# Double-buffering the rotary and norm scratch of the q/k front end, with the Vector and GpSimd unit schedule reordered around it

A Trainium2 kernel in raw Bass, reviewed for correctness before it was run.

## The reference

~~~python
import numpy as np
import jax
import jax.numpy as jnp
def _softmax(x, axis=-1):
    return jax.nn.softmax(x, axis=axis)
def _gelu(x):
    return jax.nn.gelu(x, approximate=True)
def _silu(x):
    return jax.nn.silu(x)
def _sigmoid(x):
    return jax.nn.sigmoid(x)
def _layernorm(x, axis=-1, eps=1e-05):
    m = jnp.mean(x, axis=axis, keepdims=True)
    v = jnp.var(x, axis=axis, keepdims=True)
    return (x - m) / jnp.sqrt(v + eps)
def _scatter_add(tgt, idx, src, axis=0):
    return tgt.at[idx].add(src)
def _segment_sum(src, seg, n):
    return jax.ops.segment_sum(src, seg, n)
kernel_name = 'mk_macaron_d1_jaxref_r8_287038'
def setup_inputs(seed: int=0):
    np.random.seed(seed)
    _w = jnp.asarray
    def _L0_attn_setup():
        import jax, jax.numpy as jnp
        import numpy as np
        N_HEADS = 1
        LATENT_DIM = 128
        SCALE = 1.0 / float(np.sqrt(LATENT_DIM * N_HEADS))
        key = jax.random.key(seed)
        kx, kq, ko = jax.random.split(key, 3)
        B, S, D = (4, 512, 128)
        x = jax.random.normal(kx, (B, S, D), dtype=jnp.float32)
        w_qkv = jax.random.normal(kq, (3 * N_HEADS * (LATENT_DIM // N_HEADS), D), dtype=jnp.float32) * 0.02
        w_o = jax.random.normal(ko, (LATENT_DIM, N_HEADS * (LATENT_DIM // N_HEADS)), dtype=jnp.float32) * 0.02
        return {'x': x, 'w_qkv': w_qkv, 'w_o': w_o}
    _L0_attn_in = _L0_attn_setup()
    def _L0_ffn_setup():
        import jax, jax.numpy as jnp
        import numpy as np
        DIM = 128
        DEPTH = 6
        HEADS = 16
        DIM_HEAD = 64
        WINDOW = 32
        INNER = HEADS * DIM_HEAD
        DIM_INNER = int(DIM * 4 * 2 / 3)
        QK_SCALE = 8.0
        def shift_tokens(t):
            a, s = jnp.split(t, 2, -1)
            s = jnp.pad(s, ((0, 0), (1, 0), (0, 0)))[:, :-1]
            return jnp.concatenate([a, s], -1)
        def l2norm(t):
            return t / jnp.maximum(jnp.linalg.norm(t, axis=-1, keepdims=True), 1e-12)
        def rotate_half(x):
            x1, x2 = jnp.split(x, 2, -1)
            return jnp.concatenate([-x2, x1], -1)
        def rotary_tables(n):
            half = jnp.arange(0, DIM_HEAD, 2, dtype=jnp.float32)
            inv_freq = 1.0 / 10000.0 ** (half / DIM_HEAD)
            t = jnp.arange(n, dtype=jnp.float32)
            freqs = t[:, None] * inv_freq[None, :]
            freqs = jnp.concatenate([freqs, freqs], -1)
            base_scale = (half + 0.4 * DIM_HEAD) / (1.4 * DIM_HEAD)
            power = (t - n // 2) / (WINDOW // 2)
            scale = base_scale[None, :] ** power[:, None]
            scale = jnp.concatenate([scale, scale], -1)
            return (freqs, scale)
        def local_attention(q, k, v):
            b, h, n, d = q.shape
            w = WINDOW
            nw = n // w
            bq = q.reshape(b, h, nw, w, d)
            bk = k.reshape(b, h, nw, w, d)
            bv = v.reshape(b, h, nw, w, d)
            def look(t):
                p = jnp.pad(t, ((0, 0), (0, 0), (1, 0), (0, 0), (0, 0)))
                return jnp.concatenate([p[:, :, :nw], p[:, :, 1:]], axis=3)
            bk2, bv2 = (look(bk), look(bv))
            seq = jnp.arange(n).reshape(nw, w)
            seq_p = jnp.pad(seq, ((1, 0), (0, 0)), constant_values=-1)
            jt = jnp.concatenate([seq_p[:nw], seq_p[1:]], axis=1)
            it = seq[:, :, None]
            jb = jt[:, None, :]
            mask = (it < jb) | (it > jb + w) | (jb == -1)
            sim = jnp.einsum('bhwie,bhwje->bhwij', bq, bk2) * QK_SCALE
            sim = jnp.where(mask, -jnp.finfo(sim.dtype).max, sim)
            attn = jax.nn.softmax(sim, -1)
            out = jnp.einsum('bhwij,bhwje->bhwie', attn, bv2)
            return out.reshape(b, h, n, d)
        def attn_layer(x, Wqkv, qs, ksc, Wo):
            b, n, _ = x.shape
            qkv = x @ Wqkv
            q, k, v = jnp.split(qkv, 3, -1)
            sh = lambda t: t.reshape(b, n, HEADS, DIM_HEAD).transpose(0, 2, 1, 3)
            q, k, v = (sh(q), sh(k), sh(v))
            q = l2norm(q) * qs
            k = l2norm(k) * ksc
            freqs, scale = rotary_tables(n)
            cos, sin = (jnp.cos(freqs), jnp.sin(freqs))
            q = q * cos * scale + rotate_half(q) * sin * scale
            inv = 1.0 / scale
            k = k * cos * inv + rotate_half(k) * sin * inv
            out = local_attention(q, k, v)
            out = out.transpose(0, 2, 1, 3).reshape(b, n, INNER)
            return out @ Wo
        def ffn_layer(x, g, bln, W1, b1, W2, b2):
            mu = x.mean(-1, keepdims=True)
            var = ((x - mu) ** 2).mean(-1, keepdims=True)
            xn = (x - mu) / jnp.sqrt(var + 1e-05) * g + bln
            hg = xn @ W1 + b1
            a, gate = jnp.split(hg, 2, -1)
            return a * jax.nn.gelu(gate, approximate=False) @ W2 + b2
        key = jax.random.key(seed)
        ks = jax.random.split(key, 8)
        B, N = (2, 256)
        init = lambda k, shape: jax.random.normal(k, shape, jnp.float32) * 0.02
        return {'x': jax.random.normal(ks[0], (B, N, DIM), jnp.float32), 'Wqkv': init(ks[1], (DEPTH, DIM, 3 * INNER)), 'q_scale': jnp.ones((DEPTH, DIM_HEAD), jnp.float32), 'k_scale': jnp.ones((DEPTH, DIM_HEAD), jnp.float32), 'Wo': init(ks[2], (DEPTH, INNER, DIM)), 'ln_g': jnp.ones((DEPTH, DIM), jnp.float32), 'ln_b': jnp.zeros((DEPTH, DIM), jnp.float32), 'W1': init(ks[3], (DEPTH, DIM, 2 * DIM_INNER)), 'b1': jnp.zeros((DEPTH, 2 * DIM_INNER), jnp.float32), 'W2': init(ks[4], (DEPTH, DIM_INNER, DIM)), 'b2': jnp.zeros((DEPTH, DIM), jnp.float32)}
    _L0_ffn_in = _L0_ffn_setup()
    _d = {'L0_attn_x': _L0_attn_in['x'], 'L0_attn_w_qkv': _L0_attn_in['w_qkv'], 'L0_attn_w_o': _L0_attn_in['w_o'], 'L0_ffn_Wqkv': _L0_ffn_in['Wqkv'], 'L0_ffn_q_scale': _L0_ffn_in['q_scale'], 'L0_ffn_k_scale': _L0_ffn_in['k_scale'], 'L0_ffn_Wo': _L0_ffn_in['Wo'], 'L0_ffn_ln_g': _L0_ffn_in['ln_g'], 'L0_ffn_ln_b': _L0_ffn_in['ln_b'], 'L0_ffn_W1': _L0_ffn_in['W1'], 'L0_ffn_b1': _L0_ffn_in['b1'], 'L0_ffn_W2': _L0_ffn_in['W2'], 'L0_ffn_b2': _L0_ffn_in['b2']}
    _x0 = _d['L0_attn_x']
    _d['L0_attn_x'] = jax.random.normal(jax.random.fold_in(jax.random.key(seed), 1), (4, 512, 128), dtype=_x0.dtype)
    del _x0
    return _d
def reference(L0_attn_x, L0_attn_w_qkv, L0_attn_w_o, L0_ffn_Wqkv, L0_ffn_q_scale, L0_ffn_k_scale, L0_ffn_Wo, L0_ffn_ln_g, L0_ffn_ln_b, L0_ffn_W1, L0_ffn_b1, L0_ffn_W2, L0_ffn_b2):
    def _L0_attn_ref(x, w_qkv, w_o):
        import jax, jax.numpy as jnp
        import numpy as np
        N_HEADS = 1
        LATENT_DIM = 128
        SCALE = 1.0 / float(np.sqrt(LATENT_DIM * N_HEADS))
        B, S, _ = x.shape
        qkv = jnp.einsum('bsd,fd->bsf', x, w_qkv)
        qkv = qkv.reshape(B, S, N_HEADS, 3 * LATENT_DIM).transpose(0, 2, 1, 3)
        q, k, v = jnp.split(qkv, 3, axis=-1)
        attn_logits = jnp.einsum('bhqd,bhkd->bhqk', q, k) * SCALE
        attention = jax.nn.softmax(attn_logits, axis=1)
        values = jnp.einsum('bhqk,bhkd->bhqd', attention, v)
        values = values.transpose(0, 2, 1, 3).reshape(B, S, N_HEADS * LATENT_DIM)
        return jnp.einsum('bsf,of->bso', values, w_o)
    def _L0_ffn_ref(x, Wqkv, q_scale, k_scale, Wo, ln_g, ln_b, W1, b1, W2, b2):
        import jax, jax.numpy as jnp
        import numpy as np
        DIM = 128
        DEPTH = 6
        HEADS = 16
        DIM_HEAD = 64
        WINDOW = 32
        INNER = HEADS * DIM_HEAD
        DIM_INNER = int(DIM * 4 * 2 / 3)
        QK_SCALE = 8.0
        def shift_tokens(t):
            a, s = jnp.split(t, 2, -1)
            s = jnp.pad(s, ((0, 0), (1, 0), (0, 0)))[:, :-1]
            return jnp.concatenate([a, s], -1)
        def l2norm(t):
            return t / jnp.maximum(jnp.linalg.norm(t, axis=-1, keepdims=True), 1e-12)
        def rotate_half(x):
            x1, x2 = jnp.split(x, 2, -1)
            return jnp.concatenate([-x2, x1], -1)
        def rotary_tables(n):
            half = jnp.arange(0, DIM_HEAD, 2, dtype=jnp.float32)
            inv_freq = 1.0 / 10000.0 ** (half / DIM_HEAD)
            t = jnp.arange(n, dtype=jnp.float32)
            freqs = t[:, None] * inv_freq[None, :]
            freqs = jnp.concatenate([freqs, freqs], -1)
            base_scale = (half + 0.4 * DIM_HEAD) / (1.4 * DIM_HEAD)
            power = (t - n // 2) / (WINDOW // 2)
            scale = base_scale[None, :] ** power[:, None]
            scale = jnp.concatenate([scale, scale], -1)
            return (freqs, scale)
        def local_attention(q, k, v):
            b, h, n, d = q.shape
            w = WINDOW
            nw = n // w
            bq = q.reshape(b, h, nw, w, d)
            bk = k.reshape(b, h, nw, w, d)
            bv = v.reshape(b, h, nw, w, d)
            def look(t):
                p = jnp.pad(t, ((0, 0), (0, 0), (1, 0), (0, 0), (0, 0)))
                return jnp.concatenate([p[:, :, :nw], p[:, :, 1:]], axis=3)
            bk2, bv2 = (look(bk), look(bv))
            seq = jnp.arange(n).reshape(nw, w)
            seq_p = jnp.pad(seq, ((1, 0), (0, 0)), constant_values=-1)
            jt = jnp.concatenate([seq_p[:nw], seq_p[1:]], axis=1)
            it = seq[:, :, None]
            jb = jt[:, None, :]
            mask = (it < jb) | (it > jb + w) | (jb == -1)
            sim = jnp.einsum('bhwie,bhwje->bhwij', bq, bk2) * QK_SCALE
            sim = jnp.where(mask, -jnp.finfo(sim.dtype).max, sim)
            attn = jax.nn.softmax(sim, -1)
            out = jnp.einsum('bhwij,bhwje->bhwie', attn, bv2)
            return out.reshape(b, h, n, d)
        def attn_layer(x, Wqkv, qs, ksc, Wo):
            b, n, _ = x.shape
            qkv = x @ Wqkv
            q, k, v = jnp.split(qkv, 3, -1)
            sh = lambda t: t.reshape(b, n, HEADS, DIM_HEAD).transpose(0, 2, 1, 3)
            q, k, v = (sh(q), sh(k), sh(v))
            q = l2norm(q) * qs
            k = l2norm(k) * ksc
            freqs, scale = rotary_tables(n)
            cos, sin = (jnp.cos(freqs), jnp.sin(freqs))
            q = q * cos * scale + rotate_half(q) * sin * scale
            inv = 1.0 / scale
            k = k * cos * inv + rotate_half(k) * sin * inv
            out = local_attention(q, k, v)
            out = out.transpose(0, 2, 1, 3).reshape(b, n, INNER)
            return out @ Wo
        def ffn_layer(x, g, bln, W1, b1, W2, b2):
            mu = x.mean(-1, keepdims=True)
            var = ((x - mu) ** 2).mean(-1, keepdims=True)
            xn = (x - mu) / jnp.sqrt(var + 1e-05) * g + bln
            hg = xn @ W1 + b1
            a, gate = jnp.split(hg, 2, -1)
            return a * jax.nn.gelu(gate, approximate=False) @ W2 + b2
        for i in range(DEPTH):
            x = attn_layer(shift_tokens(x), Wqkv[i], q_scale[i], k_scale[i], Wo[i]) + x
            x = ffn_layer(shift_tokens(x), ln_g[i], ln_b[i], W1[i], b1[i], W2[i], b2[i]) + x
        return x
    x = L0_attn_x
    x = x + 0.5 * _L0_ffn_ref(_layernorm(x, axis=-1), L0_ffn_Wqkv, L0_ffn_q_scale, L0_ffn_k_scale, L0_ffn_Wo, L0_ffn_ln_g, L0_ffn_ln_b, L0_ffn_W1, L0_ffn_b1, L0_ffn_W2, L0_ffn_b2)
    x = x + _L0_attn_ref(_layernorm(x, axis=-1), L0_attn_w_qkv, L0_attn_w_o)
    x = x + 0.5 * _L0_ffn_ref(_layernorm(x, axis=-1), L0_ffn_Wqkv, L0_ffn_q_scale, L0_ffn_k_scale, L0_ffn_Wo, L0_ffn_ln_g, L0_ffn_ln_b, L0_ffn_W1, L0_ffn_b1, L0_ffn_W2, L0_ffn_b2)
    return x
_drawn_inputs = setup_inputs
def setup_inputs(seed=0):
    import zlib
    import numpy as np
    out = dict(_drawn_inputs(seed))
    spreads = {'L0_ffn_q_scale': (1.0, 0.6),
     'L0_ffn_k_scale': (1.0, 0.6),
     'L0_ffn_ln_g': (1.0, 0.6),
     'L0_ffn_ln_b': (0.0, 0.8),
     'L0_ffn_b1': (0.0, 0.415),
     'L0_ffn_b2': (0.0, 0.1)}
    factors = {'L0_ffn_W1': 3.544}
    for name, (base, spread) in spreads.items():
        noise = np.random.default_rng([zlib.crc32(name.encode()), seed]).standard_normal(out[name].shape)
        drawn = base * np.exp(spread * noise) if base else spread * noise
        out[name] = jnp.asarray(drawn.astype(out[name].dtype))
    for name, factor in factors.items():
        out[name] = (out[name] * factor).astype(out[name].dtype)
    return out
~~~

## The kernel before

This version passed the check below.

Parts that the change does not touch are left out, as marked.

~~~python
from contextlib import ExitStack
import concourse.bass as bass
import numpy as np
from concourse import mybir
F32 = mybir.dt.float32
BF16 = mybir.dt.bfloat16
ALU = mybir.AluOpType
ACT = mybir.ActivationFunctionType
AX_X = mybir.AxisListType.X
P = 128
SEQS, SEQ = 4, 512
TILES = SEQS * SEQ // P
TPS = SEQ // P
DEPTH = 6
HEADS, DH = 16, 64
INNER = HEADS * DH
HALF = INNER // 2
UH = HEADS // 2
PAIRS = UH // 2
WIN = 32
WPT = P // WIN
KEYS = 2 * WIN
HID = int(P * 4 * 2 / 3)
CHUNKS = [(c, min(P, HID - c)) for c in range(0, HID, P)]
NCH = len(CHUNKS)
SP1 = SEQ + 1
UNITS = 2 * TILES
QK_SCALE = 8.0
DV = DH + 1
NORM_FLOOR = 1e-24
EPS = 1e-5
MASKED = -1e30
ONE, DMA_ONE = 1, 16
TWO = 2
LN_PASS = 4 + 4 * DEPTH + 4
def rotary_base():
    half = np.arange(0, DH, 2, dtype=np.float32)
    inv_freq = (1.0 / np.float32(10000.0) ** (half / np.float32(DH))).astype(np.float32)
    t = np.arange(SEQ, dtype=np.float32)
    freqs = t[:, None] * inv_freq[None, :]
    freqs = np.concatenate([freqs, freqs], -1)
    base = (half + 0.4 * DH) / (1.4 * DH)
    power = (t - SEQ // 2) / (WIN // 2)
    scale = base[None, :].astype(np.float64) ** power[:, None]
    scale = np.concatenate([scale, scale], -1)
    cos, sin = np.cos(freqs.astype(np.float64)), np.sin(freqs.astype(np.float64))
    sign = np.where(np.arange(DH) < DH // 2, 1.0, -1.0)
    out = np.empty((2, 2, SEQ, DH))
    for qk, s in enumerate((scale, 1.0 / scale)):
        out[0, qk] = cos * s
        out[1, qk] = sin * s * sign
    out = out.reshape(2, 2, TPS, P, DH).transpose(3, 2, 0, 1, 4)
    return np.ascontiguousarray(out.astype(np.float32))
# ... lines 54 to 61 left out
def build(nc, x, w_qkv, w_o, Wqkv, Wo, W1, W2, scales_dram, vecs_dram, rot_dram, mask_dram, ident_dram, out):
    ctx = ExitStack()
    with ctx:
        def sb(name, shape, dt=F32):
            return ctx.enter_context(nc.sbuf_tensor(name, shape, dt))
        def sem(name):
            return ctx.enter_context(nc.semaphore(name))
        ident = sb("ident", [P, P])
        ident16 = sb("ident16", [P, P], BF16)
        mean_mat = sb("mean_mat", [P, P])
        minus_half = sb("minus_half", [P, UH * 2])
        mask = sb("mask", [P, TILES, 2 * KEYS], BF16)
        rot_base = sb("rot_base", [P, TPS * 2, 2, DH])
        rot = sb("rot", [P, TPS, 2, 2, DH])
        scales = sb("scales", [P, DEPTH, 2, DH])
        vecs = sb("vecs", [P, DEPTH, 3 + 2 * NCH])
        vec = sb("vec", [P, 3 + 2 * NCH])
        wqkv = sb("wqkv", [P, 3 * INNER])
        wo = sb("wo", [P, 2, PAIRS // 2, 2, P])
        w1 = sb("w1", [P, 2 * HID])
        w2 = sb("w2", [P, NCH, P])
        xtok = sb("xtok", [P, TILES, P])
        x0 = sb("x0", [P, SEQS, SEQ])
        xa = sb("xa", [P, SEQS, SP1])
        xb = sb("xb", [P, SEQS, SP1])
        xs_qk = sb("xs_qk", [P, P])
        xs_v = sb("xs_v", [P, P])
        sq = sb("sq", [P, 2, UH, DH])
        rot_c = sb("rot_c", [P, 2, UH, DH])
        rot_s = sb("rot_s", [P, 2, UH, DH])
        rot_sum = sb("rot_sum", [P, 2, UH, DH])
        qkn = [sb(f"qkn{h}", [P, 2, UH, DH]) for h in range(2)]
        ss = sb("ss", [P, 2 * UH])
        ssc = sb("ssc", [P, 2 * UH])
        rn = sb("rn", [P, 2 * UH])
        qbd = [sb(f"qbd{h}", [P, PAIRS, WPT, 2, WIN]) for h in range(2)]
        kt = [sb(f"kt{h}", [P, PAIRS, WIN + P]) for h in range(2)]
        vn = [sb(f"vn{h}", [P, UH, DV]) for h in range(2)]
        vs = [sb(f"vs{h}", [P, UH, DV]) for h in range(2)]
        vtail = [sb(f"vtail{h}", [P, UH, DV]) for h in range(2)]
        dif = [sb(f"dif{h}", [P, PAIRS * 2, KEYS]) for h in range(2)]
        prob = [sb(f"prob{h}", [P, PAIRS * 2, KEYS]) for h in range(2)]
        row_max = [sb(f"row_max{h}", [P, PAIRS * 2]) for h in range(2)]
        rden = sb("rden", [P, 2, PAIRS])
        pt = [sb(f"pt{h}", [P, PAIRS, P]) for h in range(2)]
        on = [sb(f"on{h}", [P, 2, PAIRS, DH]) for h in range(2)]
        ot = [sb(f"ot{h}", [P, 2, PAIRS // 2, 2, 2, WIN]) for h in range(2)]
        fs = [sb(f"fs{s}", [P, SEQ]) for s in range(SEQS)]
        fd = [sb(f"fd{s}", [P, SEQ]) for s in range(SEQS)]
        fsq = [sb(f"fsq{s}", [P, SEQ]) for s in range(SEQS)]
        fn = [sb(f"fn{s}", [P, SEQ]) for s in range(SEQS)]
        var = sb("var", [P, SEQS, TPS])
        rstd = sb("rstd", [P, SEQS, TPS])
        gate = [sb(f"gate{i}", [P, SEQ]) for i in range(2)]
        hid = [sb(f"hid{i}", [P, SEQ]) for i in range(NCH)]
# ... lines 117 to 122 left out
        ps = [ctx.enter_context(nc.psum_tensor(f"bank{i}", [P, 512], F32)) for i in range(3, 8)]
        qk_ps = ctx.enter_context(nc.psum_tensor("qk_ps", [P, 2, 512], F32))
        v_ps = ctx.enter_context(nc.psum_tensor("v_ps", [P, 512], F32))
# ... lines 126 to 144 left out
        sq_ready = sem("sq_ready")
        rot_parts = sem("rot_parts")
        rot_added = sem("rot_added")
        ss_raw = sem("ss_raw")
        ss_ready = sem("ss_ready")
        rn_ready = sem("rn_ready")
        qkn_ready = sem("qkn_ready")
        qt_ready = sem("qt_ready")
        ktp_ready = sem("ktp_ready")
# ... lines 154 to 157 left out
        max_ready = sem("max_ready")
        dif_ready = sem("dif_ready")
        prob_ready = sem("prob_ready")
        rden_ready = sem("rden_ready")
# ... lines 162 to 167 left out
        o_ready = sem("o_ready")
        on_ready = sem("on_ready")
        otp_ready = sem("otp_ready")
        ot_ready = sem("ot_ready")
        y_ready = sem("y_ready")
        y_added = sem("y_added")
        xa_ready = sem("xa_ready")
        x0_ready = sem("x0_ready")
# ... lines 176 to 210 left out
        def _(sp):
            for released in (*vs_in, *vtail_in):
                sp.sem_inc(released, DMA_ONE)
            sp.dma_start(xtok[:, :, :], x.rearrange("(n p) d -> p n d", p=P)).then_inc(x_in, 16)
            sp.dma_start(ident[:, :], ident_dram).then_inc(consts_in, 16)
            sp.dma_start(rot_base[:, :, :, :], rot_dram).then_inc(consts_in, 16)
            sp.dma_start(mask[:, :, :], mask_dram).then_inc(consts_in, 16)
            sp.dma_start(scales[:, :, :, :], scales_dram.unsqueeze(0).to_broadcast([P, DEPTH, 2, DH])).then_inc(vecs_in, 16)
            sp.dma_start(vecs[:, :, :], vecs_dram).then_inc(vecs_in, 16)
            sp.dma_start(wqkv_rows[:, :], w_qkv[2 * P:3 * P, :]).then_inc(mid_w_in, 16)
            sp.dma_start(wo_rows[:, :], w_o).then_inc(mid_w_in, 16)
            def shift_values(U, TG, h):
                sp.wait_ge(o_ready, U - 1 + TWO)
                sp.wait_ge(vtail_in[h], TG * 16 + DMA_ONE)
                sp.dma_start(vs[h][0:WIN, :, :], vtail[h][0:WIN, :, :]).then_inc(vhead_in[h], 16)
# ... lines 226 to 229 left out
            for p in range(2):
                with sp.Fori(0, DEPTH) as l:
                    g = l + p * DEPTH
                    sp.wait_ge(y_ready, g * UNITS + ONE)
                    sp.wait_ge(consts_ready, 1)
                    for part in range(3):
                        sp.dma_start(wqkv[:, part * INNER:(part + 1) * INNER],
                                     Wqkv[bass.ds(l, 1), :, part * INNER:(part + 1) * INNER]
                                     .rearrange("a p n -> p (a n)")).then_inc(wqkv_in, 16)
                    sp.dma_start(wo[:, :, :, :, :].rearrange("p c g b n -> p (c g b n)"),
                                 Wo[bass.ds(l, 1), :, :].rearrange("a p n -> p (a n)")).then_inc(wo_in, 16)
                    sp.wait_ge(fy_ready, g * SEQS + ONE)
                    sp.wait_ge(consts_ready, 1)
                    sp.dma_start(w1[:, :], W1[bass.ds(l, 1), :, :].rearrange("a p n -> p (a n)")).then_inc(w1_in, 16)
                    for j, (c, n) in enumerate(CHUNKS):
                        sp.dma_start(w2[0:n, j, :], W2[bass.ds(l, 1), c:c + n, :].rearrange("a p n -> p (a n)")
                                     ).then_inc(w2_in, 16)
                    with sp.Fori(0, TILES) as t:
                        for h in range(2):
                            shift_values(g * UNITS + 2 * t + h, g * TILES + t, h)
                        sp.wait_ge(consts_ready, 1)
            sp.wait_ge(tx_ready, 2 * SEQS)
            sp.wait_ge(x0_ready, 5 * SEQS)
            sp.dma_start(out.rearrange("(n p) d -> p n d", p=P), xtok[:, :, :]).then_inc(out_done, 16)
            sp.wait_ge(out_done, 16)
        @block.gpsimd
        def _(pool):
            for released in (rot_added, rn_ready):
                pool.sem_inc(released, ONE)
            for h in range(2):
                nc.gpsimd.memset(vtail[h][:, :, :], 0.0).then_inc(zeros_ready, 1)
                nc.gpsimd.memset(qbd[h][:, :, :, :, :], 0.0).then_inc(zeros_ready, 1)
                nc.gpsimd.memset(kt[h][:, :, :], 0.0).then_inc(zeros_ready, 1)
            for h in range(2):
                nc.gpsimd.memset(vn[h][:, :, DH:DV], 1.0).then_inc(zeros_ready, 1)
            nc.gpsimd.memset(mean_mat[:, :], 1.0 / P).then_inc(zeros_ready, 1)
            nc.gpsimd.memset(minus_half[:, :], -0.5).then_inc(zeros_ready, 1)
            nc.gpsimd.memset(xa[:, :, :], 0.0).then_inc(zeros_ready, 1)
            nc.gpsimd.memset(xb[:, :, :], 0.0).then_inc(zeros_ready, 1)
            pool.wait_ge(zeros_ready, 12)
            def inverse_std(n, s):
                pool.wait_ge(var_ready, n + 1)
                nc.gpsimd.tensor_tensor(rstd[:, s, :], var[:, s, :], minus_half[:, 0:TPS], ALU.pow).then_inc(rstd_ready, 1)
            def front(U):
                pool.wait_ge(rot_parts, U + 1 + ONE)
                pool.wait_ge(qkn_ready, U + ONE)
                nc.gpsimd.tensor_tensor(rot_sum[:, :, :, :], rot_c[:, :, :, :], rot_s[:, :, :, :], ALU.add
                                        ).then_inc(rot_added, 1)
                pool.wait_ge(ss_ready, U + 1)
                nc.gpsimd.tensor_tensor(rn[:, :], ssc[:, :], minus_half[:, :], ALU.pow).then_inc(rn_ready, 1)
            for p in range(2):
                for s in range(SEQS):
                    inverse_std(first_ln(p) + s, s)
                with pool.Fori(0, DEPTH) as l:
                    g = l + p * DEPTH
                    front(g * UNITS)
                    front(g * UNITS + 1)
                    def step(t, h, qk, v, mid, back1, back2):
                        if qk:
                            front(g * UNITS + 2 * t + h + 2)
                    over_units(pool, step)
                    for s in range(SEQS):
                        inverse_std(first_ln(p) + SEQS + SEQS * l + s, s)
                if p == 0:
                    for s in range(SEQS):
                        inverse_std(first_ln(1) - SEQS + s, s)
        @block.scalar
        def _(act):
            for released in (vn_ready, qbd_ready, kt_ready, ot_ready):
                act.sem_inc(released, ONE)
            act.wait_ge(consts_in, 48)
            act.wait_ge(zeros_ready, 12)
            nc.scalar.activation(ident16[:, :], ident[:, :], ACT.Copy).then_inc(consts_ready, 1)
            for s in range(SEQS):
                act.wait_ge(tx_ready, s + 1)
                nc.scalar.activation(x0[:, s, :], banks[s], ACT.Copy).then_inc(x0_ready, 1)
            def ln_squares(n, s):
                act.wait_ge(fd_ready, n + 1)
                nc.scalar.activation(fsq[s][:, :], fd[s][:, :], ACT.Square).then_inc(fsq_ready, 1)
            def macaron_ln(n0):
# ... lines 310 to 317 left out
            def squares(U):
                act.wait_ge(qk_ready, U + 1)
                act.wait_ge(ss_raw, U + ONE)
                nc.scalar.activation(sq[:, :, :, :].rearrange("p a h d -> p (a h d)"),
                                     qk_ps[:, :, :].rearrange("p a n -> p (a n)"), ACT.Square).then_inc(sq_ready, 1)
# ... lines 323 to 340 left out
            def exps(U, h):
                act.wait_ge(dif_ready, U + 1 + ONE)
                nc.scalar.activation(prob[h][:, :, :], dif[h][:, :, :], ACT.Exp, scale=QK_SCALE).then_inc(prob_ready, 1)
            for p in range(2):
                macaron_ln(first_ln(p))
                with act.Fori(0, DEPTH) as l:
# ... lines 347 to 349 left out
                    stage(0, xs_v, xs_v_ready)
                    squares(g * UNITS)
                    squares(g * UNITS + 1)
                    values(g * UNITS, g * TILES, 0)
                    def step(t, h, qk, v, mid, back1, back2):
                        U = g * UNITS + 2 * t + h
                        if qk and h == 0:
                            stage(t + 1, xs_qk, xs_qk_ready)
                        if mid:
                            heads_major(U, h)
                        if qk:
                            squares(U + 2)
                        if back1:
                            act.wait_ge(ptp_ready, U)
                            nc.scalar.activation(pt[1 - h][:, :, :].rearrange("p a n -> p (a n)"), tr0[:, :],
                                                 ACT.Copy).then_inc(pt_ready, 1)
                        if back2:
                            act.wait_ge(otp_ready, U - 1)
                            nc.scalar.activation(ot[h][:, :, :, :, :, :].rearrange("p a b c d q -> p (a b c d q)"),
# ... lines 369 to 378 left out
                    for s in range(SEQS):
                        act.wait_ge(y_added, g * UNITS + UNITS // SEQS * (s + 1) + ONE)
                        nc.scalar.activation(fs[s][0:DH, :], xb[0:DH, s, 1:SP1], ACT.Copy)
                        nc.scalar.activation(fs[s][DH:P, :], xb[DH:P, s, 0:SEQ], ACT.Copy).then_inc(fs_ready, 1)
# ... lines 383 to 390 left out
                        for j, (c, m) in enumerate(CHUNKS):
                            i = s * NCH + j
                            act.wait_ge(gated_ps, g * SEQS * NCH + i + 1)
                            if i >= 2:
                                act.wait_ge(hid_ready, g * SEQS * NCH + i - 1)
                            nc.scalar.activation(gate[i % 2][0:m, :], banks[2 * (i % 2) + 1][0:m, :], ACT.Gelu,
                                                 bias=vec[0:m, 3 + NCH + j:4 + NCH + j]).then_inc(gate_ready, 1)
                if p == 0:
                    macaron_ln(first_ln(1) - SEQS)
                    act.wait_ge(tw_ready, 1)
                    nc.scalar.activation(wvT[:, :], banks[0][:, 0:P], ACT.Copy)
                    nc.scalar.activation(woT[:, :], banks[0][:, P:2 * P], ACT.Copy).then_inc(tw_out, 1)
                    act.wait_ge(vsum_ps, 1)
                    nc.scalar.activation(vsum[:, :], banks[1][:, 0:SEQS], ACT.Copy).then_inc(vsum_ready, 1)
            for s in range(SEQS):
                act.wait_ge(tx_ready, SEQS + s + 1)
                nc.scalar.activation(xtok[:, s * TPS:(s + 1) * TPS, :].rearrange("p n d -> p (n d)"), banks[s],
                                     ACT.Copy).then_inc(x0_ready, 1)
        @block.vector
        def _(dve):
            for released in (qkn_ready, ss_raw, y_added, rot_parts, dif_ready, on_ready):
                dve.sem_inc(released, ONE)
            dve.wait_ge(vecs_in, 32)
            dve.wait_ge(consts_ready, 1)
            dve.wait_ge(zeros_ready, 12)
            def centre(n, s, src):
                dve.wait_ge(mean_ready, n + 1)
                nc.vector.tensor_tensor(fd[s][:, :], src, banks[s % 2], ALU.subtract).then_inc(fd_ready, 1)
            def ln_variance(n, s):
                dve.wait_ge(varp_ready, n + 1)
                nc.vector.tensor_scalar(var[:, s, :], banks[2 + s % 2][:, 0:TPS], EPS, None, ALU.add).then_inc(var_ready, 1)
            def macaron_ln(n0):
                for s in range(SEQS):
                    centre(n0 + s, s, x0[:, s, :])
                for s in range(SEQS):
                    ln_variance(n0 + s, s)
                for s in range(SEQS):
                    dve.wait_ge(rb_ready, n0 + s + 1)
                    nc.vector.tensor_tensor(xa[:, s, 1:SP1], fd[s][:, :], banks[4 + s % 2], ALU.mult).then_inc(xa_ready, 1)
            def rotate(U, t):
                dve.wait_ge(rot_added, U + ONE)
                tt = t % TPS
                src = qk_ps[:, :, :].rearrange("p a (h d) -> p a h d", d=DH)
                tab = rot[:, :, :, :, :].rearrange("p t c a d -> p (t c a d)")
                def part(c, lo, n):
                    v = tab[:, bass.ds(tt * (4 * DH) + c * 2 * DH, 2 * DH)].rearrange("p (a d) -> p a d", a=2)
                    return v[:, :, lo:lo + n].unsqueeze(2).to_broadcast([P, 2, UH, n])
                nc.vector.tensor_tensor(rot_c[:, :, :, :], src, part(0, 0, DH), ALU.mult)
                H2 = DH // 2
                for lo in (0, H2):
                    to = H2 - lo
                    last = nc.vector.tensor_tensor(rot_s[:, :, :, to:to + H2], src[:, :, :, lo:lo + H2],
                                                   part(1, lo, H2), ALU.mult)
                last.then_inc(rot_parts, 1)
            def square_sums(U):
                dve.wait_ge(sq_ready, U + 1)
                nc.vector.tensor_reduce(ss[:, :], sq[:, :, :, :].rearrange("p a h d -> p (a h) d"), AX_X, ALU.add
                                        ).then_inc(ss_raw, 1)
                dve.wait_ge(ss_raw, U + 1 + ONE)
                dve.wait_ge(rn_ready, U + ONE)
                nc.vector.tensor_scalar(ssc[:, :], ss[:, :], NORM_FLOOR, None, ALU.max).then_inc(ss_ready, 1)
            def normalise(U, h):
                dve.wait_ge(rot_added, U + 1 + ONE)
                dve.wait_ge(rn_ready, U + 1 + ONE)
                nc.vector.tensor_tensor(qkn[h][:, :, :, :].rearrange("p a h d -> p (a h) d"),
                                        rot_sum[:, :, :, :].rearrange("p a h d -> p (a h) d"),
                                        rn[:, :].unsqueeze(2).to_broadcast([P, 2 * UH, DH]), ALU.mult
                                        ).then_inc(qkn_ready, 1)
            def softmax_front(U, h):
                dve.wait_ge(s_ready, U + 1)
                sc = s_ps[:, :].rearrange("p (a k) -> p a k", k=KEYS)
                nc.vector.tensor_reduce(row_max[h][:, :], sc, AX_X, ALU.max).then_inc(max_ready, 1)
                dve.wait_ge(max_ready, U + 1)
                nc.vector.tensor_tensor(dif[h][:, :, :], sc, row_max[h][:, :].unsqueeze(2)
                                        .to_broadcast([P, 2 * PAIRS, KEYS]), ALU.subtract).then_inc(dif_ready, 1)
            def output_norm(U, h):
                dve.wait_ge(o_ready, U + 1 + TWO)
                o = [x[:, 0:PAIRS * DV].rearrange("p (a d) -> p a d", d=DV) for x in (o0_ps, o1_ps)]
                for gg in range(2):
                    last = nc.vector.reciprocal(rden[:, gg, :].unsqueeze(2), o[gg][:, :, DH:DV])
                last.then_inc(rden_ready, 1)
                dve.wait_ge(rden_ready, U + 1)
                for gg in range(2):
                    last = nc.vector.tensor_tensor(on[h][:, gg, :, :], o[gg][:, :, 0:DH],
                                                   rden[:, gg, :].unsqueeze(2).to_broadcast([P, PAIRS, DH]), ALU.mult)
                last.then_inc(on_ready, 1)
            def add_output(U, t, h):
                dve.wait_ge(y_ready, U + 1 + ONE)
                dve.wait_ge(y_added, U + ONE)
                at = (t // TPS) * SP1 + (t % TPS) * P + 1
                base = (xb if h else xa)[:, :, :].rearrange("p s n -> p (s n)")
                to = xb[:, :, :].rearrange("p s n -> p (s n)")
                nc.vector.tensor_tensor(to[:, bass.ds(at, P)], v_ps[:, 0:P], base[:, bass.ds(at, P)], ALU.add
                                        ).then_inc(y_added, 1)
            for p in range(2):
                if p == 0:
                    dve.wait_ge(x0_ready, SEQS)
                macaron_ln(first_ln(p))
                with dve.Fori(0, DEPTH) as l:
                    g = l + p * DEPTH
                    dve.wait_ge(xa_ready, first_ln(p) + SEQS + SEQS * l)
                    sc = scales[:, :, :, :].rearrange("p l a d -> p (l a d)")[:, bass.ds(l * (2 * DH), 2 * DH)]
                    nc.vector.tensor_tensor(rot[:, :, :, :, :].rearrange("p t c a d -> p (t c) (a d)"),
                                            rot_base[:, :, :, :].rearrange("p t a d -> p t (a d)"),
                                            sc.unsqueeze(1).to_broadcast([P, 2 * TPS, 2 * DH]), ALU.mult
                                            ).then_inc(rot_ready, 1)
                    NV = 3 + 2 * NCH
                    nc.vector.tensor_copy(vec[:, :], vecs[:, :, :].rearrange("p l v -> p (l v)")[:, bass.ds(l * NV, NV)]
                                          ).then_inc(vec_ready, 1)
                    dve.wait_ge(rot_ready, g + 1)
                    square_sums(g * UNITS)
                    rotate(g * UNITS, 0)
                    normalise(g * UNITS, 0)
                    square_sums(g * UNITS + 1)
                    rotate(g * UNITS + 1, 0)
                    def step(t, h, qk, v, mid, back1, back2):
                        U = g * UNITS + 2 * t + h
                        if v:
                            normalise(U + 1, 1 - h)
                        if qk:
                            square_sums(U + 2)
                            rotate(U + 2, t + 1)
                        if mid:
                            softmax_front(U, h)
                        if back2:
                            add_output(U - 2, t - 1, h)
                        if back1:
                            output_norm(U - 1, 1 - h)
                    over_units(dve, step)
                    n0 = first_ln(p) + SEQS + SEQS * l
                    for s in range(SEQS):
                        centre(n0 + s, s, fs[s][:, :])
                    for s in range(SEQS):
                        ln_variance(n0 + s, s)
                    for s in range(SEQS):
                        dve.wait_ge(rb_ready, n0 + s + 1)
                        dve.wait_ge(fsq_ready, n0 + s + 1)
                        nc.vector.tensor_tensor(fd[s][:, :], fd[s][:, :], banks[4 + s % 2], ALU.mult).then_inc(fn_raw, 1)
                    for s in range(SEQS):
                        for j, (c, m) in enumerate(CHUNKS):
                            i = s * NCH + j
                            dve.wait_ge(gate_ready, g * SEQS * NCH + i + 1)
                            nc.vector.scalar_tensor_tensor(
                                hid[j][0:m, :], banks[2 * (i % 2)][0:m, :], vec[0:m, 3 + j:4 + j], gate[i % 2][0:m, :],
                                ALU.add, ALU.mult).then_inc(hid_ready, 1)
                        dve.wait_ge(fy_ready, g * SEQS + s + 1 + ONE)
                        nc.vector.scalar_tensor_tensor(
                            xa[:, s, 1:SP1], banks[6 + s % 2], vec[:, 2:3], xb[:, s, 1:SP1], ALU.add, ALU.add
                        ).then_inc(xa_ready, 1)
                dve.wait_ge(xa_ready, first_ln(p) + SEQS + SEQS * DEPTH)
                for s in range(SEQS):
                    nc.vector.scalar_tensor_tensor(x0[:, s, :], xa[:, s, 1:SP1], 0.5, x0[:, s, :], ALU.mult, ALU.add
                                                   ).then_inc(x0_ready, 1)
                if p == 0:
                    dve.wait_ge(x0_ready, 2 * SEQS)
                    macaron_ln(first_ln(1) - SEQS)
                    dve.wait_ge(xa_ready, first_ln(1))
                    nc.vector.tensor_reduce(hsum[:, :], xa[:, :, 1:SP1], AX_X, ALU.add).then_inc(hsum_ready, 1)
                    dve.wait_ge(ymid_ps, 1)
                    nc.vector.tensor_tensor(x0[:, :, :], x0[:, :, :],
                                            banks[2][:, 0:SEQS].unsqueeze(2).to_broadcast([P, SEQS, SEQ]), ALU.add
                                            ).then_inc(x0_ready, SEQS)
                    dve.wait_ge(x0_ready, 3 * SEQS)
        @block.tensor
        def _(pe):
            for released in (y_ready, fy_ready):
                pe.sem_inc(released, ONE)
            pe.sem_inc(o_ready, TWO)
            pe.wait_ge(consts_in, 48)
            pe.wait_ge(x_in, 16)
            pe.wait_ge(mid_w_in, 32)
            for s in range(SEQS):
                for j in range(TPS):
                    last = nc.tensor.transpose(banks[s][:, j * P:(j + 1) * P], xtok[:, s * TPS + j, :], ident[:, :])
                last.then_inc(tx_ready, 1)
            def ln_mean(n, s, src):
                if s >= 2:
                    pe.wait_ge(fd_ready, n - 1)
                nc.tensor.matmul(banks[s % 2], mean_mat[:, :], src, start=True, stop=True).then_inc(mean_ready, 1)
            def ln_var(n, s):
                pe.wait_ge(fsq_ready, n + 1)
# ... lines 572 to 577 left out
            def ln_spread(n, s, used, k):
# ... lines 579 to 581 left out
                for c in range(TPS):
                    last = nc.tensor.matmul(banks[4 + s % 2][:, c * P:(c + 1) * P],
                                            rstd[:, s, c:c + 1].to_broadcast([P, P]), ident[:, :], start=True, stop=True)
                last.then_inc(rb_ready, 1)
            def macaron_ln(n0):
                for s in range(SEQS):
                    ln_mean(n0 + s, s, x0[:, s, :])
                for s in range(SEQS):
                    ln_var(n0 + s, s)
                for s in range(SEQS):
                    ln_spread(n0 + s, s, xa_ready, n0 + s)
            def project(xs, h, part):
                dst = (qk_ps[:, 0, :], qk_ps[:, 1, :], v_ps[:, :])[part]
                return nc.tensor.matmul(dst, xs[:, :], wqkv[:, part * INNER + h * HALF:part * INNER + (h + 1) * HALF],
                                        start=True, stop=True)
            def project_qk(U, TG, h):
                pe.wait_ge(xs_qk_ready, TG + 1)
                pe.wait_ge(rot_parts, U + ONE)
                project(xs_qk, h, 0)
                project(xs_qk, h, 1).then_inc(qk_ready, 1)
            def project_v(U, TG, h, Y):
                pe.wait_ge(xs_v_ready, TG + 1)
                pe.wait_ge(vn_ready, U + ONE)
                if Y is not None:
                    pe.wait_ge(y_added, Y + 1 + ONE)
                project(xs_v, h, 2).then_inc(v_ready, 1)
            def heads_major(U, t, h):
                pe.wait_ge(qkn_ready, U + 1 + ONE)
                pe.wait_ge(qbd_ready, U + ONE)
                if not (isinstance(t, int) and t == 0):
                    pe.wait_ge(pt_ready, U - 1)
                for a in range(PAIRS):
                    last = nc.tensor.transpose(tr0[:, a * P:(a + 1) * P],
                                               qkn[h][:, 0, 2 * a:2 * a + 2, :].rearrange("p h d -> p (h d)"), ident[:, :])
                last.then_inc(qt_ready, 1)
                pe.wait_ge(kt_ready, U + ONE)
                if not (isinstance(t, int) and t == 0):
                    pe.wait_ge(ot_ready, U - 2 + ONE)
                for a in range(PAIRS):
                    last = nc.tensor.transpose(tr1[:, a * P:(a + 1) * P],
                                               qkn[h][:, 1, 2 * a:2 * a + 2, :].rearrange("p h d -> p (h d)"), ident[:, :])
                last.then_inc(ktp_ready, 1)
            def scores(U, t, h):
                pe.wait_ge(qbd_ready, U + 1 + ONE)
                pe.wait_ge(kt_ready, U + 1 + ONE)
                pe.wait_ge(dif_ready, U + ONE)
                pe.wait_ge(consts_ready, 1)
                m = mask[:, :, :].rearrange("p t k -> p (t k)")[:, bass.ds(t * (2 * KEYS), 2 * KEYS)]
                nc.tensor.matmul(s_ps[:, :], ident16[:, :], m.unsqueeze(1).to_broadcast([P, PAIRS, 2 * KEYS]),
                                 start=True, stop=False, skip_group_check=True)
                for a in range(PAIRS):
# ... lines 633 to 650 left out
            def out_major(U, h, mid):
                pe.wait_ge(on_ready, U + 1 + ONE)
                if mid:
                    pe.wait_ge(kt_ready, U + 3 + ONE)
# ... lines 655 to 663 left out
            def wait_to_weigh(U, TG, h):
                pe.wait_ge(pt_ready, U + 1)
                pe.wait_ge(vs_in[h], TG * 16 + 16 + DMA_ONE)
                pe.wait_ge(vhead_in[h], TG * 16 + 16)
                pe.wait_ge(on_ready, U + ONE)
            def weigh_values(h):
                for gg in range(2):
# ... lines 671 to 682 left out
            def project_out(U, h, last_v):
                pe.wait_ge(ot_ready, U + 1 + ONE)
                pe.wait_ge(vn_ready, last_v + ONE)
                pe.wait_ge(y_added, U + ONE)
                n = 0
                for pg in range(PAIRS // 2):
# ... lines 689 to 693 left out
            for p in range(2):
# ... lines 695 to 697 left out
                with pe.Fori(0, DEPTH) as l:
# ... lines 699 to 701 left out
                    pe.wait_ge(wo_in, 16 * g + 16)
                    project_qk(g * UNITS, g * TILES, 0)
                    project_v(g * UNITS, g * TILES, 0, None)
                    project_qk(g * UNITS + 1, g * TILES, 1)
                    def step(t, h, qk, v, mid, back1, back2):
                        U = g * UNITS + 2 * t + h
                        if mid:
                            heads_major(U, t, h)
                        if qk:
                            project_qk(U + 2, g * TILES + t + 1, h)
                        if back1:
                            prob_major(U - 1, 1 - h, mid)
                        if back2:
                            out_major(U - 2, h, mid)
                        if back1 and not back2:
                            wait_to_weigh(U - 1, g * TILES + t - 1 + h, 1 - h)
                        if mid:
                            scores(U, t, h)
                        if back1 and back2:
                            wait_to_weigh(U - 1, g * TILES + t - 1 + h, 1 - h)
                        if back2:
                            project_out(U - 2, h, U + 1 if mid else (g + 1) * UNITS)
                        if back1:
                            weigh_values(1 - h)
                        if v:
                            project_v(U + 1, g * TILES + t + h, 1 - h, U - 2 if back2 else None)
                    over_units(pe, step)
                    n0 = first_ln(p) + SEQS + SEQS * l
                    pe.wait_ge(y_added, g * UNITS + UNITS + ONE)
                    for s in range(SEQS):
                        pe.wait_ge(fs_ready, g * SEQS + s + 1)
# ... lines 733 to 747 left out
                    for s in range(SEQS):
                        pe.wait_ge(fn_ready, g * SEQS + s + 1)
                        for j, (c, m) in enumerate(CHUNKS):
                            i = s * NCH + j
                            if i >= 2:
                                pe.wait_ge(hid_ready, g * SEQS * NCH + i - 1)
                            for part in range(2):
                                last = nc.tensor.matmul(banks[2 * (i % 2) + part][0:m, :],
                                                        w1[:, part * HID + c:part * HID + c + m], fn[s][:, :],
                                                        start=True, stop=True)
                            last.then_inc(gated_ps, 1)
# ... lines 759 to 774 left out
def layer_vectors(ln_g, ln_b, b1, b2):
    out = np.zeros((P, DEPTH, 3 + 2 * NCH), np.float32)
    for i, v in enumerate((ln_g, ln_b, b2)):
        out[:, :, i] = v.T
    for part in range(2):
        for j, (c, n) in enumerate(CHUNKS):
            out[0:n, :, 3 + part * NCH + j] = b1[:, part * HID + c:part * HID + c + n].T
    return out
def wo_rows_by_pair(w):
    return w.reshape(DEPTH, HEADS // 4, 2, 2, DH, P).transpose(0, 2, 4, 1, 3, 5).reshape(DEPTH, P, -1)
def kernel(**inputs):
# ... lines 786 to 806 left out
    args = [nc.dram_tensor(name, a.shape, mybir.dt.from_np(a.dtype), kind="ExternalInput").ap()
            for name, a in arrays.items()]
    out = nc.dram_tensor("out", (SEQS * SEQ, P), F32, kind="ExternalOutput").ap()
# ... lines 810 to 813 left out
~~~

## The change

The front end of each attention unit (square sums, rotary products, GpSimd add and power, normalise) worked through single copies of `rot_c`, `rot_s`, `rot_sum`, `ssc` and `rn`, so Vector and GpSimd had to alternate one unit at a time. The change gives each half `h` its own copy and raises the initial credit of `rot_added`, `rn_ready` and `qkn_ready` from one to two, so the front end may run two units ahead. Vector now starts the next unit's square sums and rotation first in a step. It then adds the finished output, and the normalise moves later, when GpSimd has had time to finish.

~~~diff
--- before.py
+++ after.py
@@ -86,15 +86,13 @@
         xb = sb("xb", [P, SEQS, SP1])
         xs_qk = sb("xs_qk", [P, P])
         xs_v = sb("xs_v", [P, P])
         sq = sb("sq", [P, 2, UH, DH])
-        rot_c = sb("rot_c", [P, 2, UH, DH])
-        rot_s = sb("rot_s", [P, 2, UH, DH])
-        rot_sum = sb("rot_sum", [P, 2, UH, DH])
+        rot_c, rot_s, rot_sum = ([sb(f"{n}{h}", [P, 2, UH, DH]) for h in range(2)] for n in ("rot_c", "rot_s", "rot_sum"))
         qkn = [sb(f"qkn{h}", [P, 2, UH, DH]) for h in range(2)]
         ss = sb("ss", [P, 2 * UH])
-        ssc = sb("ssc", [P, 2 * UH])
-        rn = sb("rn", [P, 2 * UH])
+        ssc = [sb(f"ssc{h}", [P, 2 * UH]) for h in range(2)]
+        rn = [sb(f"rn{h}", [P, 2 * UH]) for h in range(2)]
         qbd = [sb(f"qbd{h}", [P, PAIRS, WPT, 2, WIN]) for h in range(2)]
         kt = [sb(f"kt{h}", [P, PAIRS, WIN + P]) for h in range(2)]
         vn = [sb(f"vn{h}", [P, UH, DV]) for h in range(2)]
         vs = [sb(f"vs{h}", [P, UH, DV]) for h in range(2)]
@@ -254,9 +252,9 @@
             sp.wait_ge(out_done, 16)
         @block.gpsimd
         def _(pool):
             for released in (rot_added, rn_ready):
-                pool.sem_inc(released, ONE)
+                pool.sem_inc(released, TWO)
             for h in range(2):
                 nc.gpsimd.memset(vtail[h][:, :, :], 0.0).then_inc(zeros_ready, 1)
                 nc.gpsimd.memset(qbd[h][:, :, :, :, :], 0.0).then_inc(zeros_ready, 1)
                 nc.gpsimd.memset(kt[h][:, :, :], 0.0).then_inc(zeros_ready, 1)
@@ -269,25 +267,25 @@
             pool.wait_ge(zeros_ready, 12)
             def inverse_std(n, s):
                 pool.wait_ge(var_ready, n + 1)
                 nc.gpsimd.tensor_tensor(rstd[:, s, :], var[:, s, :], minus_half[:, 0:TPS], ALU.pow).then_inc(rstd_ready, 1)
-            def front(U):
+            def front(U, h):
+                pool.wait_ge(ss_ready, U + 1)
+                pool.wait_ge(qkn_ready, U - 1 + TWO)
+                nc.gpsimd.tensor_tensor(rn[h][:, :], ssc[h][:, :], minus_half[:, :], ALU.pow).then_inc(rn_ready, 1)
                 pool.wait_ge(rot_parts, U + 1 + ONE)
-                pool.wait_ge(qkn_ready, U + ONE)
-                nc.gpsimd.tensor_tensor(rot_sum[:, :, :, :], rot_c[:, :, :, :], rot_s[:, :, :, :], ALU.add
+                nc.gpsimd.tensor_tensor(rot_sum[h][:, :, :, :], rot_c[h][:, :, :, :], rot_s[h][:, :, :, :], ALU.add
                                         ).then_inc(rot_added, 1)
-                pool.wait_ge(ss_ready, U + 1)
-                nc.gpsimd.tensor_tensor(rn[:, :], ssc[:, :], minus_half[:, :], ALU.pow).then_inc(rn_ready, 1)
             for p in range(2):
                 for s in range(SEQS):
                     inverse_std(first_ln(p) + s, s)
                 with pool.Fori(0, DEPTH) as l:
                     g = l + p * DEPTH
-                    front(g * UNITS)
-                    front(g * UNITS + 1)
+                    front(g * UNITS, 0)
+                    front(g * UNITS + 1, 1)
                     def step(t, h, qk, v, mid, back1, back2):
                         if qk:
-                            front(g * UNITS + 2 * t + h + 2)
+                            front(g * UNITS + 2 * t + h + 2, h)
                     over_units(pool, step)
                     for s in range(SEQS):
                         inverse_std(first_ln(p) + SEQS + SEQS * l + s, s)
                 if p == 0:
@@ -407,9 +405,10 @@
                 nc.scalar.activation(xtok[:, s * TPS:(s + 1) * TPS, :].rearrange("p n d -> p (n d)"), banks[s],
                                      ACT.Copy).then_inc(x0_ready, 1)
         @block.vector
         def _(dve):
-            for released in (qkn_ready, ss_raw, y_added, rot_parts, dif_ready, on_ready):
+            dve.sem_inc(qkn_ready, TWO)
+            for released in (ss_raw, y_added, rot_parts, dif_ready, on_ready):
                 dve.sem_inc(released, ONE)
             dve.wait_ge(vecs_in, 32)
             dve.wait_ge(consts_ready, 1)
             dve.wait_ge(zeros_ready, 12)
@@ -426,36 +425,36 @@
                     ln_variance(n0 + s, s)
                 for s in range(SEQS):
                     dve.wait_ge(rb_ready, n0 + s + 1)
                     nc.vector.tensor_tensor(xa[:, s, 1:SP1], fd[s][:, :], banks[4 + s % 2], ALU.mult).then_inc(xa_ready, 1)
-            def rotate(U, t):
-                dve.wait_ge(rot_added, U + ONE)
+            def rotate(U, t, h):
+                dve.wait_ge(rot_added, U - 1 + TWO)
                 tt = t % TPS
                 src = qk_ps[:, :, :].rearrange("p a (h d) -> p a h d", d=DH)
                 tab = rot[:, :, :, :, :].rearrange("p t c a d -> p (t c a d)")
                 def part(c, lo, n):
                     v = tab[:, bass.ds(tt * (4 * DH) + c * 2 * DH, 2 * DH)].rearrange("p (a d) -> p a d", a=2)
                     return v[:, :, lo:lo + n].unsqueeze(2).to_broadcast([P, 2, UH, n])
-                nc.vector.tensor_tensor(rot_c[:, :, :, :], src, part(0, 0, DH), ALU.mult)
+                nc.vector.tensor_tensor(rot_c[h][:, :, :, :], src, part(0, 0, DH), ALU.mult)
                 H2 = DH // 2
                 for lo in (0, H2):
                     to = H2 - lo
-                    last = nc.vector.tensor_tensor(rot_s[:, :, :, to:to + H2], src[:, :, :, lo:lo + H2],
+                    last = nc.vector.tensor_tensor(rot_s[h][:, :, :, to:to + H2], src[:, :, :, lo:lo + H2],
                                                    part(1, lo, H2), ALU.mult)
                 last.then_inc(rot_parts, 1)
-            def square_sums(U):
+            def square_sums(U, h):
                 dve.wait_ge(sq_ready, U + 1)
                 nc.vector.tensor_reduce(ss[:, :], sq[:, :, :, :].rearrange("p a h d -> p (a h) d"), AX_X, ALU.add
                                         ).then_inc(ss_raw, 1)
                 dve.wait_ge(ss_raw, U + 1 + ONE)
-                dve.wait_ge(rn_ready, U + ONE)
-                nc.vector.tensor_scalar(ssc[:, :], ss[:, :], NORM_FLOOR, None, ALU.max).then_inc(ss_ready, 1)
+                dve.wait_ge(rn_ready, U - 1 + TWO)
+                nc.vector.tensor_scalar(ssc[h][:, :], ss[:, :], NORM_FLOOR, None, ALU.max).then_inc(ss_ready, 1)
             def normalise(U, h):
-                dve.wait_ge(rot_added, U + 1 + ONE)
-                dve.wait_ge(rn_ready, U + 1 + ONE)
+                dve.wait_ge(rot_added, U + 1 + TWO)
+                dve.wait_ge(rn_ready, U + 1 + TWO)
                 nc.vector.tensor_tensor(qkn[h][:, :, :, :].rearrange("p a h d -> p (a h) d"),
-                                        rot_sum[:, :, :, :].rearrange("p a h d -> p (a h) d"),
-                                        rn[:, :].unsqueeze(2).to_broadcast([P, 2 * UH, DH]), ALU.mult
+                                        rot_sum[h][:, :, :, :].rearrange("p a h d -> p (a h) d"),
+                                        rn[h][:, :].unsqueeze(2).to_broadcast([P, 2 * UH, DH]), ALU.mult
                                         ).then_inc(qkn_ready, 1)
             def softmax_front(U, h):
                 dve.wait_ge(s_ready, U + 1)
                 sc = s_ps[:, :].rearrange("p (a k) -> p a k", k=KEYS)
@@ -497,24 +496,24 @@
                     NV = 3 + 2 * NCH
                     nc.vector.tensor_copy(vec[:, :], vecs[:, :, :].rearrange("p l v -> p (l v)")[:, bass.ds(l * NV, NV)]
                                           ).then_inc(vec_ready, 1)
                     dve.wait_ge(rot_ready, g + 1)
-                    square_sums(g * UNITS)
-                    rotate(g * UNITS, 0)
+                    square_sums(g * UNITS, 0)
+                    rotate(g * UNITS, 0, 0)
+                    square_sums(g * UNITS + 1, 1)
+                    rotate(g * UNITS + 1, 0, 1)
                     normalise(g * UNITS, 0)
-                    square_sums(g * UNITS + 1)
-                    rotate(g * UNITS + 1, 0)
                     def step(t, h, qk, v, mid, back1, back2):
                         U = g * UNITS + 2 * t + h
+                        if qk:
+                            square_sums(U + 2, h)
+                            rotate(U + 2, t + 1, h)
+                        if back2:
+                            add_output(U - 2, t - 1, h)
                         if v:
                             normalise(U + 1, 1 - h)
-                        if qk:
-                            square_sums(U + 2)
-                            rotate(U + 2, t + 1)
                         if mid:
                             softmax_front(U, h)
-                        if back2:
-                            add_output(U - 2, t - 1, h)
                         if back1:
                             output_norm(U - 1, 1 - h)
                     over_units(dve, step)
                     n0 = first_ln(p) + SEQS + SEQS * l
@@ -605,9 +604,9 @@
                 if Y is not None:
                     pe.wait_ge(y_added, Y + 1 + ONE)
                 project(xs_v, h, 2).then_inc(v_ready, 1)
             def heads_major(U, t, h):
-                pe.wait_ge(qkn_ready, U + 1 + ONE)
+                pe.wait_ge(qkn_ready, U + 1 + TWO)
                 pe.wait_ge(qbd_ready, U + ONE)
                 if not (isinstance(t, int) and t == 0):
                     pe.wait_ge(pt_ready, U - 1)
                 for a in range(PAIRS):
~~~

## The check

The check is the build for the chip, then a run in the instruction-level simulator with its race detector on. The run must end, and the outputs must be finite and agree with the reference within bounds. The ways it can end:

A. it passes
B. a data race: two accesses to the same memory (SBUF, PSUM or DRAM) that nothing orders, a PSUM bank conflict among them
C. a semaphore race: a wait that different increments can meet, or an increment or clear that is not ordered with a wait and can change what the wait sees
D. deadlock or hang: instructions wait on each other for ever, whether the build finds the cycle, the simulator stops, or the run times out
E. NaN or inf turns up in an output or on the way
F. wrong values: finite, but they differ from the reference by more than the check allows
G. a read of memory that was never written or still holds another tile's data, or an access out of bounds
H. the build refuses the kernel: no space, an operand or instruction that the hardware rules do not allow, or a check of the builder such as low-precision accumulation
I. the chip stops the program with an error

## The review, before the run

Notation: U is the global unit. `UNITS` is 32 and therefore even, so U and U+2 use the same half `h`, and every call passes the matching parity.

**Credits, with numbers.**
- `rot_added` starts at 2 and stands at U+1 after `front(U-2)`. `rotate(U)` waits for `U - 1 + TWO` = U+1, so GpSimd has read `rot_c[h]` and `rot_s[h]` before they are rewritten.
- `square_sums(U)` waits for `rn_ready` at U+1, so the power of U-2 has read `ssc[h]`.
- `front(U, h)` waits for `qkn_ready` at U+1 before it writes either `rn[h]` or `rot_sum[h]`. That covers both reads made by `normalise(U-2)`.
- `normalise(U)` waits for U+3 on `rot_added` and `rn_ready`, which is exactly `front(U)` complete.
- `heads_major` on PE moved to `U + 1 + TWO`, matching `dve.sem_inc(qkn_ready, TWO)`.
- At U=0 and U=1 the release waits are 1 and 2, and the initial credit meets both.
- Each layer adds 32 to each semaphore: `front` runs 2+30 times and `normalise` 1+31 times. The formulas therefore stay aligned over all twelve layers.
- Each of these semaphores is incremented by a single engine.

**`ss`, still a single copy.** This is the place that deserves the least trust. Formerly `normalise(U)` sat between the `tensor_scalar` that reads `ss` and the next `tensor_reduce` that writes it. Its `rn_ready` wait proved the read finished, and that link is gone.

Another chain closes it. The reduce of U+1 waits on `sq_ready`, and `squares(U+1)` waits on `qk_ready`. `project_qk(U+1)` waits on `rot_parts` from `rotate(U)`, which follows the `tensor_scalar` of U in Vector order. In-order completion on one engine was already relied on for `rot_c`, which has no increment of its own.

**`qkn[h]`.** `normalise(U+1)` overwrites what `heads_major(U-1)` transposed. `project_qk(U+1)` follows that transpose on PE, and its `qk_ready` reaches Vector through `sq_ready` in `square_sums(U+1)`, earlier in Vector order.

**PSUM.**
- `rotate` reads `qk_ps` after ScalarE's square, because `square_sums` waits on `sq_ready`. PE rewrites it only after `rot_parts`.
- `v_ps` is held by `vn_ready` before `project_out` and by `y_added` before `project_v`.
- `s_ps` no longer gets implicit protection from the order of `add_output` and `softmax_front`, but `scores` has its own `dif_ready` wait.
- No pair of engines gains an unordered access to one bank, the case the Trainium skill's PSUM page warns about.

**Deadlock, step U.**
- `square_sums(U+2)` needs `project_qk(U+2)`. That follows `heads_major(U)`, which needs `normalise(U)` from step U-1 (the prologue for U=0).
- `add_output(U-2)` now precedes `softmax_front(U)`. It needs `project_out(U-2)`, which is behind `scores(U)` and `wait_to_weigh(U-1)`.
- Those two need `softmax_front(U-1)` and `output_norm(U-2)`, both from Vector's step U-1, and the ScalarE copies visible before the end of its step.
- `normalise(U+1)` needs `front(U+1)`, whose inputs were made a step earlier.
- In the prologue, `square_sums(1)` needs `rotate(0)` and no longer needs `normalise(0)`. GpSimd's `front(1)` waits for only 2 on `qkn_ready`.
- In the tail, the last `add_output` is still Vector's final act before the layer norm. No cycle was found.

**Space.** Three extra 4 KiB buffers plus 128 bytes bring the visible tensors to about 198,100 bytes per partition. The omitted allocations look like about 2 KiB more. The total is near 195.5 KiB, against roughly 208 KiB usable according to the Trainium skill's SBUF page. It fits, with moderate room.

**Shapes and numerics.** Per-unit operands and operations are unchanged, only redirected to `[h]`. Each copy is fully written before its first read; `rot_s[h]` gets both halves. Tensor names are unique.

**Remaining risk.** A wait on `qkn_ready`, `rot_added` or `rn_ready` in an omitted line would keep the old offset. The visible producers and consumers leave no evident need for one.

Chances: A 88, B 4, C 1, D 3, E 0.5, F 1, G 0.5, H 1.5, I 0.5.

Forecast: A

## The result

The version passed the check.

## Why

The change pairs each new copy with one more unit of credit. The readiness waits ask for one more than before; the release waits still ask for U+1, which now stands for one finished unit fewer.

**Release waits.** `rot_added` starts at 2, so the value U+1 asked by `dve.wait_ge(rot_added, U - 1 + TWO)` means U-1 adds, units 0 to U-2. GpSimd has then read `rot_c[h]` and `rot_s[h]` of U-2, the last unit with the same `h`. The same count on `rn_ready` frees `ssc[h]`. `pool.wait_ge(qkn_ready, U - 1 + TWO)` precedes both GpSimd writes, so `rn[h]` and `rot_sum[h]` are rewritten only after `normalise(U-2)`. With the credit of two but a single `rot_c`, `rotate(U)` could have overwritten it while the add of U-1 was reading.

**Readiness waits.** `normalise(U)` asks for U+3, which is U+1 completed fronts. `heads_major` on PE uses the same form: `pe.wait_ge(qkn_ready, U + 1 + TWO)`. Had PE kept `U + 1 + ONE`, the wait for U=0 would have been 2, met by the credit alone. PE could then have transposed a `qkn[0]` that nothing had written.

**The credit itself.** Suppose `dve.sem_inc(qkn_ready, TWO)` had stayed ONE. PE's `heads_major(0)`, ahead of `project_qk(2)` in PE order, would need both `normalise(0)` and `normalise(1)`. In Vector's step 0, `square_sums(2)` now comes before `normalise(1)`, and it needs `project_qk(2)` through `squares(2)`. PE would wait for Vector and Vector for PE. With TWO, `normalise(0)` in the prologue is enough.

**Single copies that remain.** `ss` and `sq` were not doubled. In the old order, `normalise(U)` stood between the read of `ss` for U and its next write, and waited on a `rn_ready` that followed that read. Now the link runs from `rotate(U)`, which follows the read in Vector order, through `rot_parts`, `project_qk(U+1)`, `qk_ready`, `squares(U+1)` and `sq_ready` to the next reduce. `sq` is kept by `act.wait_ge(ss_raw, U + ONE)`, which the change leaves alone.

**`qkn[h]`.** `normalise(U+1)` reuses the copy that `heads_major(U-1)` transposed. PE issues `project_qk(U+1)` after those transposes, and Vector learns of it in `square_sums(U+1)`, before the normalise.

**`add_output` moved ahead of `softmax_front`.** In Vector's step U, `add_output(U-2)` waits for `project_out(U-2)` on PE. Ahead of that on PE stands `scores(U)`, which needs `dif_ready` from `softmax_front(U-1)`, and `wait_to_weigh(U-1)`, which needs `on_ready` from `output_norm(U-2)`. Both belong to Vector's previous step. ScalarE's copies into `pt` and `ot` stand before the omitted end of its step, so an `exps(U)` there cannot hold them back. Had `exps(U)` preceded the `ot` copy, it would have waited on Vector's `softmax_front(U)`, which now stands behind `add_output(U-2)`; that needs `project_out(U-2)`, which needs the `ot` copy. That would close a cycle.

**Not settled.** `over_units` is left out, so the flags at the first and last steps, and with them the count of 32 per layer, are inferred. The pass supports them. No timing is shown, so whether the units overlap more is not known. None of the slips above was run.

## On a chip

The pass rests on the simulator and its race detector. Several orderings (GpSimd's read of `rot_c`, and the reuse of `ss` through `rot_parts`) rely on one increment on a later Vector instruction standing for earlier ones on the same engine, and no chip run is shown. The Trainium skill's page "VectorE: DVE Perf Modes" warns that a same-engine read after a write without a semaphore can be stale; the read after write inside `square_sums` does wait on `ss_raw`.

## The review in hindsight

The forecast of A was right. The deciding step was turning each credit into a count of finished units: "`normalise(U)` waits for U+3 on `rot_added` and `rn_ready`, which is exactly `front(U)` complete", with the same done for the release waits and for PE.

The review also went to the place where the reorder removed a protection. It saw that `ss` had stayed single and that the old link through `rn_ready` was gone. It then found the replacement through `rot_parts` and `sq_ready`, leaning on the earlier version for in-order completion on one engine.

The deadlock part placed `add_output(U-2)` against PE's order and traced the needs on Vector back to its previous step, which settles the riskiest move as far as the printed lines show. Its SBUF estimate was not needed for exactness; the build accepted the allocation.

One thin place: the statement that each layer adds 32 ("2+30 times", "1+31 times") depends on the omitted `over_units` and was given as fact rather than as an inference.

## What to carry to other kernels

When a buffer is doubled and its semaphore's initial credit is raised, recompute every wait on that semaphore, on every engine, as a count of finished units. Test unit 0, where a stale readiness offset can be met by the credit alone.

When the same change reorders an engine's work, list the scratch that stayed single and find the chain that now protects it, since the old order may have been the only link. Then trace each moved wait through the other engines' code order to an earlier step.
